# The GpSimd engine's hold step before each batch of row gathers, with its new SBUF scratch column, and a tidied memset of the ones column in the vector program

A Trainium2 kernel in raw Bass, reviewed for correctness before it was run.

## The reference

~~~python
import numpy as np
import jax
import jax.numpy as jnp
def _softmax(x, axis=-1):
    return jax.nn.softmax(x, axis=axis)
def _gelu(x):
    return jax.nn.gelu(x, approximate=True)
def _silu(x):
    return jax.nn.silu(x)
def _sigmoid(x):
    return jax.nn.sigmoid(x)
def _layernorm(x, axis=-1, eps=1e-05):
    m = jnp.mean(x, axis=axis, keepdims=True)
    v = jnp.var(x, axis=axis, keepdims=True)
    return (x - m) / jnp.sqrt(v + eps)
def _scatter_add(tgt, idx, src, axis=0):
    return tgt.at[idx].add(src)
def _segment_sum(src, seg, n):
    return jax.ops.segment_sum(src, seg, n)
kernel_name = 'mk_gnn_ffn_d1_gnn_r8_32ab7c'
def setup_inputs(seed: int=0):
    np.random.seed(seed)
    _w = jnp.asarray
    def _rec_inputs():
        import jax
        import jax.numpy as jnp
        _gk = jax.random.key(seed)
        x = -0.0002117 + 1 * jax.random.normal(jax.random.fold_in(_gk, 1), (12500, 256), jnp.float32)
        _s = jax.random.randint(jax.random.fold_in(_gk, 2), (100000,), 0, 12500, jnp.int32)
        _d = jax.random.randint(jax.random.fold_in(_gk, 3), (100000,), 0, 12500, jnp.int32)
        _loop = jnp.arange(12500, dtype=jnp.int32)
        src = jnp.concatenate([_s, _d, _loop])
        dst = jnp.concatenate([_d, _s, _loop])
        _o = jnp.argsort(dst, stable=True)
        src = src[_o]
        dst = dst[_o]
        return (x, src, dst)
    x, src, dst = _rec_inputs()
    def _L0_gnn_setup():
        import jax, jax.numpy as jnp
        import numpy as np
        N_NODES = 12500
        N_EDGES = 400000
        D_IN = 256
        D_OUT = 256
        LEAKY_SLOPE = 0.01
        key = jax.random.key(seed)
        ks = jax.random.split(key, 8)
        s_in = 1.0 / np.sqrt(D_IN)
        s_out = 1.0 / np.sqrt(D_OUT)
        return {'features': jax.random.normal(ks[0], (N_NODES, D_IN), dtype=jnp.float32), 'indices': jax.random.randint(ks[1], (2, N_EDGES), 0, N_NODES, dtype=jnp.int64), 'W_layer': jax.random.uniform(ks[2], (D_OUT, D_IN), jnp.float32, -s_in, s_in), 'b_layer': jax.random.uniform(ks[3], (D_OUT,), jnp.float32, -s_in, s_in), 'w_a1': jax.random.uniform(ks[4], (1, D_OUT), jnp.float32, -s_out, s_out), 'b_a1': jax.random.uniform(ks[5], (1,), jnp.float32, -s_out, s_out), 'w_a2': jax.random.uniform(ks[6], (1, D_OUT), jnp.float32, -s_out, s_out), 'b_a2': jax.random.uniform(ks[7], (1,), jnp.float32, -s_out, s_out)}
    _L0_gnn_all = _L0_gnn_setup()
    _L0_gnn_in = {k: v for k, v in _L0_gnn_all.items() if k in ('W_layer', 'b_layer', 'w_a1', 'b_a1', 'w_a2', 'b_a2')}
    del _L0_gnn_all
    def _L0_ffn_setup():
        import jax, jax.numpy as jnp
        import numpy as np
        B, N, D = (16, 512, 256)
        NUM_EXPERTS, TOP_K, HEADS = (4, 2, 4)
        N_EDGES = 131072
        LN_EPS = 1e-05
        def _layernorm(x, g, b):
            mu = x.mean(-1, keepdims=True)
            var = ((x - mu) ** 2).mean(-1, keepdims=True)
            return (x - mu) * jax.lax.rsqrt(var + LN_EPS) * g + b
        def _forward(x, edge_index, W_gat, att_src, att_dst, b_gat, ln_gamma, ln_beta, W1, b1, W2, b2):
            Bc, Nc, Dc = x.shape
            M = Bc * Nc
            x_flat = x.reshape(M, Dc)
            h = (x_flat @ W_gat).reshape(M, HEADS, NUM_EXPERTS)
            loops = jnp.arange(M, dtype=edge_index.dtype)
            src = jnp.concatenate([edge_index[0], loops])
            dst = jnp.concatenate([edge_index[1], loops])
            a_src = (h * att_src).sum(-1)
            a_dst = (h * att_dst).sum(-1)
            e = jax.nn.leaky_relu(a_src[src] + a_dst[dst], negative_slope=0.2)
            e_max = jax.ops.segment_max(e, dst, num_segments=M)
            ee = jnp.exp(e - e_max[dst])
            denom = jax.ops.segment_sum(ee, dst, num_segments=M)
            alpha = ee / (denom[dst] + 1e-16)
            msg = h[src] * alpha[:, :, None]
            agg = jax.ops.segment_sum(msg, dst, num_segments=M).reshape(M, HEADS * NUM_EXPERTS) + b_gat
            scores = _layernorm(agg, ln_gamma, ln_beta).reshape(M, HEADS, NUM_EXPERTS).mean(1)
            scores = scores.reshape(Bc, Nc, NUM_EXPERTS)
            topk_s, topk_i = jax.lax.top_k(scores, TOP_K)
            w = jax.nn.softmax(topk_s, axis=-1)
            out = jnp.zeros_like(x)
            for ei in range(NUM_EXPERTS):
                g = jnp.where(topk_i == ei, w, 0.0).sum(-1)
                hh = jax.nn.gelu(x @ W1[ei] + b1[ei], approximate=False)
                out = out + g[..., None] * (hh @ W2[ei] + b2[ei])
            return out
        key = jax.random.key(seed)
        ks = jax.random.split(key, 8)
        s = 0.05
        return {'x': jax.random.normal(ks[0], (B, N, D), jnp.float32), 'W_gat': jax.random.normal(ks[1], (D, HEADS * NUM_EXPERTS), jnp.float32) * s, 'att_src': jax.random.normal(ks[2], (HEADS, NUM_EXPERTS), jnp.float32) * s, 'att_dst': jax.random.normal(ks[3], (HEADS, NUM_EXPERTS), jnp.float32) * s, 'b_gat': jnp.zeros((HEADS * NUM_EXPERTS,), jnp.float32), 'ln_gamma': jnp.ones((HEADS * NUM_EXPERTS,), jnp.float32), 'ln_beta': jnp.zeros((HEADS * NUM_EXPERTS,), jnp.float32), 'W1': jax.random.normal(ks[4], (NUM_EXPERTS, D, 2 * D), jnp.float32) * s, 'b1': jnp.zeros((NUM_EXPERTS, 2 * D), jnp.float32), 'W2': jax.random.normal(ks[5], (NUM_EXPERTS, 2 * D, D), jnp.float32) * s, 'b2': jnp.zeros((NUM_EXPERTS, D), jnp.float32), 'edge_index': jax.random.randint(ks[6], (2, N_EDGES), 0, B * N, jnp.int32)}
    _L0_ffn_all = _L0_ffn_setup()
    _L0_ffn_in = {k: v for k, v in _L0_ffn_all.items() if k in ('W_gat', 'att_src', 'att_dst', 'b_gat', 'ln_gamma', 'ln_beta', 'W1', 'b1', 'W2', 'b2', 'edge_index')}
    del _L0_ffn_all
    return {'x': x, 'src': src, 'dst': dst, 'L0_gnn_W_layer': _L0_gnn_in['W_layer'], 'L0_gnn_b_layer': _L0_gnn_in['b_layer'], 'L0_gnn_w_a1': _L0_gnn_in['w_a1'], 'L0_gnn_b_a1': _L0_gnn_in['b_a1'], 'L0_gnn_w_a2': _L0_gnn_in['w_a2'], 'L0_gnn_b_a2': _L0_gnn_in['b_a2'], 'L0_ffn_W_gat': _L0_ffn_in['W_gat'], 'L0_ffn_att_src': _L0_ffn_in['att_src'], 'L0_ffn_att_dst': _L0_ffn_in['att_dst'], 'L0_ffn_b_gat': _L0_ffn_in['b_gat'], 'L0_ffn_ln_gamma': _L0_ffn_in['ln_gamma'], 'L0_ffn_ln_beta': _L0_ffn_in['ln_beta'], 'L0_ffn_W1': _L0_ffn_in['W1'], 'L0_ffn_b1': _L0_ffn_in['b1'], 'L0_ffn_W2': _L0_ffn_in['W2'], 'L0_ffn_b2': _L0_ffn_in['b2'], 'L0_ffn_edge_index': _L0_ffn_in['edge_index']}
def reference(x, src, dst, L0_gnn_W_layer, L0_gnn_b_layer, L0_gnn_w_a1, L0_gnn_b_a1, L0_gnn_w_a2, L0_gnn_b_a2, L0_ffn_W_gat, L0_ffn_att_src, L0_ffn_att_dst, L0_ffn_b_gat, L0_ffn_ln_gamma, L0_ffn_ln_beta, L0_ffn_W1, L0_ffn_b1, L0_ffn_W2, L0_ffn_b2, L0_ffn_edge_index):
    import jax
    import jax.numpy as jnp
    def _L0_gnn_ref(features, indices, W_layer, b_layer, w_a1, b_a1, w_a2, b_a2):
        import jax, jax.numpy as jnp
        import numpy as np
        N_NODES = 12500
        N_EDGES = 400000
        D_IN = 256
        D_OUT = 256
        LEAKY_SLOPE = 0.01
        n = features.shape[0]
        h = features @ W_layer.T + b_layer
        a1 = (h @ w_a1.T + b_a1)[:, 0]
        a2 = (h @ w_a2.T + b_a2)[:, 0]
        row = indices[0]
        col = indices[1]
        v = jax.nn.leaky_relu(a1[row] + a2[col], negative_slope=LEAKY_SLOPE)
        m = jax.ops.segment_max(v, row, num_segments=n)
        ev = jnp.exp(v - m[row])
        s = jax.ops.segment_sum(ev, row, num_segments=n)
        att = ev / s[row]
        out = jax.ops.segment_sum(att[:, None] * h[col], row, num_segments=n)
        return out
    def _L0_ffn_ref(x, W_gat, att_src, att_dst, b_gat, ln_gamma, ln_beta, W1, b1, W2, b2, edge_index):
        import jax, jax.numpy as jnp
        import numpy as np
        B, N, D = (16, 512, 256)
        NUM_EXPERTS, TOP_K, HEADS = (4, 2, 4)
        N_EDGES = 131072
        LN_EPS = 1e-05
        def _layernorm(x, g, b):
            mu = x.mean(-1, keepdims=True)
            var = ((x - mu) ** 2).mean(-1, keepdims=True)
            return (x - mu) * jax.lax.rsqrt(var + LN_EPS) * g + b
        def _forward(x, edge_index, W_gat, att_src, att_dst, b_gat, ln_gamma, ln_beta, W1, b1, W2, b2):
            Bc, Nc, Dc = x.shape
            M = Bc * Nc
            x_flat = x.reshape(M, Dc)
            h = (x_flat @ W_gat).reshape(M, HEADS, NUM_EXPERTS)
            loops = jnp.arange(M, dtype=edge_index.dtype)
            src = jnp.concatenate([edge_index[0], loops])
            dst = jnp.concatenate([edge_index[1], loops])
            a_src = (h * att_src).sum(-1)
            a_dst = (h * att_dst).sum(-1)
            e = jax.nn.leaky_relu(a_src[src] + a_dst[dst], negative_slope=0.2)
            e_max = jax.ops.segment_max(e, dst, num_segments=M)
            ee = jnp.exp(e - e_max[dst])
            denom = jax.ops.segment_sum(ee, dst, num_segments=M)
            alpha = ee / (denom[dst] + 1e-16)
            msg = h[src] * alpha[:, :, None]
            agg = jax.ops.segment_sum(msg, dst, num_segments=M).reshape(M, HEADS * NUM_EXPERTS) + b_gat
            scores = _layernorm(agg, ln_gamma, ln_beta).reshape(M, HEADS, NUM_EXPERTS).mean(1)
            scores = scores.reshape(Bc, Nc, NUM_EXPERTS)
            topk_s, topk_i = jax.lax.top_k(scores, TOP_K)
            w = jax.nn.softmax(topk_s, axis=-1)
            out = jnp.zeros_like(x)
            for ei in range(NUM_EXPERTS):
                g = jnp.where(topk_i == ei, w, 0.0).sum(-1)
                hh = jax.nn.gelu(x @ W1[ei] + b1[ei], approximate=False)
                out = out + g[..., None] * (hh @ W2[ei] + b2[ei])
            return out
        return _forward(x, edge_index, W_gat, att_src, att_dst, b_gat, ln_gamma, ln_beta, W1, b1, W2, b2)
    edge_index = jnp.stack([src, dst])
    x = x + _L0_gnn_ref(_layernorm(x, axis=-1), edge_index, L0_gnn_W_layer, L0_gnn_b_layer, L0_gnn_w_a1, L0_gnn_b_a1, L0_gnn_w_a2, L0_gnn_b_a2)
    x = x + _L0_ffn_ref(_layernorm(x, axis=-1)[None], L0_ffn_W_gat, L0_ffn_att_src, L0_ffn_att_dst, L0_ffn_b_gat, L0_ffn_ln_gamma, L0_ffn_ln_beta, L0_ffn_W1, L0_ffn_b1, L0_ffn_W2, L0_ffn_b2, L0_ffn_edge_index)[0]
    return x
_drawn_inputs = setup_inputs
def setup_inputs(seed=0):
    import zlib
    import numpy as np
    out = dict(_drawn_inputs(seed))
    spreads = {'L0_ffn_b_gat': (0.0, 0.1),
     'L0_ffn_ln_gamma': (1.0, 0.2),
     'L0_ffn_ln_beta': (0.0, 0.1),
     'L0_ffn_b1': (0.0, 0.1),
     'L0_ffn_b2': (0.0, 0.1)}
    factors = {}
    for name, (base, spread) in spreads.items():
        noise = np.random.default_rng([zlib.crc32(name.encode()), seed]).standard_normal(out[name].shape)
        drawn = base * np.exp(spread * noise) if base else spread * noise
        out[name] = jnp.asarray(drawn.astype(out[name].dtype))
    for name, factor in factors.items():
        out[name] = (out[name] * factor).astype(out[name].dtype)
    return out
~~~

## The kernel before

This version passed the check below.

Parts that the change does not touch are left out, as marked.

~~~python
from contextlib import ExitStack, contextmanager
import numpy as np
import concourse.bass as bass
from concourse import mybir
FP32 = mybir.dt.float32
I32 = mybir.dt.int32
ALU = mybir.AluOpType
ACT = mybir.ActivationFunctionType
AX = mybir.AxisListType
P = 128
NODES = 12500
D = 256
TILES = -(-NODES // P)
PADDED = TILES * P
LAST = NODES - (TILES - 1) * P
W = 2048
HEADER_PARTS = 125
HEADERS = NODES // HEADER_PARTS
EXPERTS, HEADS, HID = 4, 4, 512
HE = HEADS * EXPERTS
EPS = 1e-5
BIG = 1e30
TAG = 0x20000000
TAG_FLOAT = float(np.array([TAG], np.int32).view(np.float32)[0])
LOW = (1 << 14) - 1
PAD_ROW = PADDED - 1
GW_IN = 24
ROW = D + 2
U = 16
# ... lines 30 to 37 left out
GNN = Graph(212500, U)
GATE = Graph(131072, U)
# ... lines 40 to 47 left out
    def n(self):
        return self.base + self.local
@contextmanager
def loop(eng, count, *tallies):
    starts = [t.n for t, _ in tallies]
    with eng.Fori(0, count) as i:
        for (t, per), s in zip(tallies, starts):
            t.base, t.local = s + i * per, 0
        yield i
    for (t, per), s in zip(tallies, starts):
        assert t.local == per, (t.local, per)
        t.base, t.local = s + count * per, 0
def halves(v, j):
    x = v.rearrange("p (x b l) -> p x b l", b=2, l=1 << j)
    return x[:, :, 0, :], x[:, :, 1, :]
def turn_buffers():
    c, order = 0, []
    for k in range(1, 11):
        c = (c + k) % 2
    c = (c + 1 + 11) % 2
    for k in range(12, 19):
        c = (c + 1) % 2
        order.append(c)
        c = (c + 1 + (k - 12)) % 2
        order.append(c)
        c = (c + 1 + 10) % 2
    order.append(c)
    return order
def program(nc, a, out, consts):
    ctx = ExitStack()
    with ctx:
        def sb(name, shape, dt=FP32):
            return ctx.enter_context(nc.sbuf_tensor(name, shape, dt))
        def sem(name):
            return ctx.enter_context(nc.semaphore(name))
        def dram(name, shape, dt=FP32):
            return nc.dram_tensor(name, shape, dt, kind="Internal").ap()
        h_table = dram("h_table", (PADDED, ROW))
        stash = dram("stash", (GNN.steps // 8, P, 8, D))
        x1_rows = dram("x1_rows", (PADDED, D))
        xT_tiles = dram("xT_tiles", (TILES, P, 2 * P))
        gate_table = dram("gate_table", (PADDED, GW_IN))
        y_rows = dram("y_rows", (PADDED, EXPERTS * D))
        gnn_blocks = dram("gnn_blocks", (P, GNN.jj), I32)
        gate_blocks = dram("gate_blocks", (P, GATE.jj), I32)
        gate_blocks_f = dram("gate_blocks_f", (1, GATE.q))
        last_steps = dram("last_steps", (TILES, 1), I32)
        R1 = sb("R1", [P, GATE.q * GW_IN])
        WK = sb("WK", [P, 17552])
        FK = sb("FK", [P, GATE.q])
        FI = sb("FI", [P, GATE.q])
        S, E, A = WK[:, 0:4112], WK[:, 4112:11792], WK[:, 11792:17552]
        sort_bufs = [S[:, 0:W], S[:, W:2 * W]]
        spare = E[:, 0:1024]
        XR = R1[:, 0:TILES * D].rearrange("p (t d) -> p t d", d=D)
        ACC = R1[:, 0:TILES * 257].rearrange("p (t d) -> p t d", d=257)
        G = R1[:, :].rearrange("p (q w) -> p q w", w=GW_IN)
        KS = A[:, 0:GNN.q]
        GI, GR = A[:, GNN.q:2 * GNN.q], A[:, 2 * GNN.q:3 * GNN.q]
        ident, iota_row = sb("ident", [P, P]), sb("iota_row", [P, P])
        signs, part_id = sb("signs", [P, 8]), sb("part_id", [P, 1])
        stat = sb("stat", [P, TILES, 2])
        rstd, shift = sb("rstd", [P, TILES]), sb("shift", [P, TILES])
        eps = sb("eps", [P, 1])
        att, att_prod = sb("att", [P, 2, HE]), sb("att_prod", [P, 2, HE])
        gate_w = sb("gate_w", [P, 2, GW_IN])
        idx_slots = sb("idx_slots", [P, U], I32)
        col, row, carry = sb("col", [P, 2]), sb("row", [1, 2 * P]), sb("carry", [1, P + 1])
        ccol = sb("ccol", [P, 1])
        ps = ctx.enter_context(nc.psum_tensor("ps", [P, 8 * 512], FP32))
        nb = A[:, GNN.q:]
        xn = [nb[:, s * 256:(s + 1) * 256] for s in range(2)]
        xT = [nb[:, 512 + s * 256:768 + s * 256] for s in range(2)]
        lin = [nb[:, 1024 + s * 258:1024 + (s + 1) * 258] for s in range(2)]
        w_nat = nb[:, 1540:2052].rearrange("p (k d) -> p k d", k=2)
        wa = nb[:, 2052:2056].rearrange("p (k w) -> p k w", k=2)
        bcol = nb[:, 2056:2058]
        ba = nb[0:1, 2058:2060]
        proj = nb[:, 2400:2916].rearrange("p (k n) -> p k n", k=2)
        bias_row, ones_row = nb[0:1, 2916:3174], nb[0:1, 3400:3528]
        bn = E[:, 1024:1024 + 6 * TILES].rearrange("p (t s) -> p t s", s=6)
        psT = [ps[:, 2048 + s * 512:2048 + s * 512 + 256] for s in range(2)]
        psL = [ps[:, 3072 + s * 512:3072 + s * 512 + 258] for s in range(2)]
        consts_in, w_in = sem("consts_in"), sem("w_in")
        x_in = [sem(f"x_in{c}") for c in range(7)]
        filled, keys_in = sem("filled"), sem("keys_in")
        dve_done, to_turn, turned = sem("dve_done"), sem("to_turn"), sem("turned")
        stat_ready, std_ready = sem("stat_ready"), sem("std_ready")
        prep_turned, prep_copied, proj_ready = sem("prep_turned"), sem("prep_copied"), sem("proj_ready")
        xn_ready, xn_turned, xT_ready = sem("xn_ready"), sem("xn_turned"), sem("xT_ready")
        lin_ready, lin_copied = sem("lin_ready"), sem("lin_copied")
        rows_out = [sem(f"rows_out{s}") for s in range(2)]
        xT_out = [sem(f"xT_out{s}") for s in range(2)]
        stashed = [sem(f"stashed{h}") for h in range(2)]
        rows_in = [sem(f"rows_in{h}") for h in range(4)]
        a_kept = sem("a_kept")
        idx_ready, idx_staged = sem("idx_ready"), sem("idx_staged")
        landed = [sem(f"landed{s}") for s in range(U)]
        rows_kept = sem("rows_kept")
        blocks_ready, blocks_out, blocks_in = sem("blocks_ready"), sem("blocks_out"), sem("blocks_in")
        hot_ready, summed, added = sem("hot_ready"), sem("summed"), sem("added")
        ones_set = sem("ones_set")
        xg_in = [sem(f"xg_in{s}") for s in range(2)]
        xg_last = sem("xg_last")
        xg_used, x1_ready, x1_out = sem("xg_used"), sem("x1_ready"), sem("x1_out")
        gate_w_in, gate_w_ready = sem("gate_w_in"), sem("gate_w_ready")
        weights_in = sem("weights_in")
        xe_in = [sem(f"xe_in{s}") for s in range(2)]
        hid_ready, gelu_done = sem("hid_ready"), sem("gelu_done")
        y_ready, y_copied = sem("y_ready"), sem("y_copied")
        y_out = [sem(f"y_out{s}") for s in range(2)]
        exp_ready, exp_done = sem("exp_ready"), sem("exp_done")
        agg_ready, agg_done = sem("agg_ready"), sem("agg_done")
        gate_in, gates_need = sem("gate_in"), sem("gates_need")
        fin_in = [sem(f"fin_in{s}") for s in range(4)]
        fin_ready = sem("fin_ready")
        fin_out = [sem(f"fin_out{s}") for s in range(4)]
        block = ctx.enter_context(nc.Block())
        NP2 = TILES // 2
        GNN_KEPT = 2 * GNN.steps // U
        GATE_KEPT = 2 * GATE.steps // U
        GNN_HOTS = GNN.steps + 8
        g_scan = [R1[:, i * GNN.q:(i + 1) * GNN.q] for i in range(16)]
        a12 = R1[:, 14 * GNN.q:16 * GNN.q].rearrange("p (q w) -> p q w", w=2)
        f_scan = [WK[:, i * GATE.q:(i + 1) * GATE.q] for i in range(13)]
        first_rows = R1[:, 0:U * ROW].rearrange("p (s w) -> p s w", w=ROW)
        gbuf = [v.rearrange("p (s w) -> p s w", w=257) for v in
                (S[:, 0:U * 257], R1[:, TILES * 257:TILES * 257 + U * 257])]
        hot = E[:, 0:U * P].rearrange("p (s n) -> p s n", n=P)
        blk_row = E[0:1, 2048:2048 + GNN.q]
        gate_slots = WK[:, 16400:16400 + U * GW_IN].rearrange("p (s w) -> p s w", w=GW_IN)
        xin = [E[:, 4096 + s * 1792:4096 + (s + 1) * 1792].rearrange("p (t d) -> p t d", d=D)
               for s in range(2)]
        w1 = WK[:, 0:4096].rearrange("p (k f) -> p k f", k=2)
        w2 = WK[:, 4096:8192].rearrange("p (c d) -> p c d", d=D)
# ... lines 183 to 185 left out
        b2_all = WK[:, 15360:16384].rearrange("p (e d) -> p e d", e=EXPERTS)
        b1_cols = sb("b1_cols", [P, 16])
        keep, block_rows = f_scan[11], f_scan[12]
        last_col, last_row = sb("last_col", [P, 1], I32), sb("last_row", [1, TILES], I32)
        def tiles_of(first, n):
            return WK[:, first:first + TILES * n].rearrange("p (t n) -> p t n", n=n)
# ... lines 192 to 197 left out
        GROUPS = TILES // 2
        @block.sync
        def _(sp):
# ... lines 201 to 212 left out
            for c in range(7):
                n = 14 if c < 6 else 13
                sp.dma_start(XR[:, 14 * c:14 * c + n, :], x_tiles[:, 14 * c:14 * c + n, :]).then_inc(x_in[c], 16)
            sp.dma_start(XR[0:LAST, TILES - 1, :], a["x"][(TILES - 1) * P:, :]).then_inc(x_in[6], 16)
# ... lines 217 to 249 left out
            def rows_back(n, h):
                sp.dma_start(gbuf[h // 2][:, 8 * (h % 2):8 * (h % 2) + 8, 0:D],
                             stash[bass.ds(n, 1)].rearrange("o p s d -> p (o s) d")).then_inc(rows_in[h], 16)
            for h in range(4):
# ... lines 254 to 284 left out
                sp.dma_start(w1[:, k, :].rearrange("p (e f) -> p e f", e=EXPERTS),
                             a["W1"].rearrange("e (k p) f -> k p e f", p=P)[k]).then_inc(weights_in, 16)
            sp.dma_start(w2, a["W2"].rearrange("e f d -> (e f) d").rearrange("(c p) d -> p c d", p=P)).then_inc(weights_in, 16)
            sp.dma_start(b1_cols[:, :], a["b1"].rearrange("e f -> (e f)").rearrange("(c p) -> p c", p=P),
                         allow_slow_non_contiguous=True).then_inc(weights_in, 16)
            sp.dma_start(b2_all.rearrange("p e d -> p (e d)"),
                         a["b2"].rearrange("e d -> (e d)").partition_broadcast(P)).then_inc(weights_in, 16)
            def load_xe(g, s):
                sp.dma_start(xe[:, s].rearrange("p t k n -> p t (k n)"),
                             xT_tiles[bass.ds(g * 2, 2), :, :].rearrange("t p n -> p t n")).then_inc(xe_in[s], 16)
            def store_y(g, s):
                sp.dma_start(y_rows[bass.ds(g * 2 * P, 2 * P), :].rearrange("(t p) n -> p t n", p=P),
                             ystage[:, s].rearrange("p t e d -> p t (e d)")).then_inc(y_out[s], 16)
            load_xe(0, 0)
            load_xe(1, 1)
            def next_group(g, s, load):
                sp.wait_ge(y_copied, (g + 1) * EXPERTS)
                store_y(g, s)
                if load:
                    load_xe(g + 2, s)
            with sp.Fori(0, GROUPS // 2 - 1) as i:
                for s in range(2):
                    next_group(i * 2 + s, s, True)
            next_group(GROUPS - 3, 0, True)
            next_group(GROUPS - 2, 1, False)
            next_group(GROUPS - 1, 0, False)
            sp.wait_ge(blocks_ready, 2)
            sp.dma_start(gate_blocks, f_scan[11][:, 0:GATE.jj].bitcast(I32)).then_inc(gate_in, 16)
            sp.wait_ge(gate_in, 16)
            sp.dma_start(f_scan[12][0:1, :].bitcast(I32), gate_blocks.rearrange("p (o j) -> o (p j)", o=1)).then_inc(gate_in, 16)
            sp.wait_ge(blocks_ready, 3)
            sp.dma_start(gate_blocks_f, f_scan[11][0:1, :]).then_inc(gate_in, 16)
            sp.wait_ge(gate_in, 48)
            sp.wait_ge(blocks_ready, 4)
            sp.dma_start(block_rows, gate_blocks_f[0, :].partition_broadcast(P)).then_inc(gate_in, 16)
            sp.wait_ge(blocks_ready, 5)
            for ap_, name in ((gat_bias, "b_gat"), (gamma, "ln_gamma"), (beta, "ln_beta")):
                sp.dma_start(ap_, a[name].partition_broadcast(P)).then_inc(gates_need, 16)
            sp.dma_start(last_steps, last_col[0:TILES, :],
                         allow_slow_non_contiguous=True).then_inc(gate_in, 16)
            sp.wait_ge(gate_in, 80)
            sp.dma_start(last_row[:, :], last_steps.rearrange("t o -> o t"),
                         allow_slow_non_contiguous=True).then_inc(gate_in, 16)
            for s in range(2):
                sp.wait_ge(y_out[s], 16 * (GROUPS // 2 + (1 - s)))
            sp.wait_ge(blocks_ready, 6)
            def load_mix(t, s):
                sp.dma_start(yin[:, s, :], y_rows[bass.ds(t * P, P), :]).then_inc(fin_in[s], 16)
                sp.dma_start(x1in[:, s, :], x1_rows[bass.ds(t * P, P), :]).then_inc(fin_in[s], 16)
            for s in range(4):
                load_mix(s, s)
            with sp.Fori(0, 23) as i:
                for s in range(4):
                    sp.wait_ge(fin_out[s], 16 * (i + 1))
                    load_mix(4 * i + 4 + s, s)
            for s in range(2):
                sp.wait_ge(fin_out[s], 16 * 24)
                load_mix(96 + s, s)
        @block.gpsimd
        def _(pool):
            r, c = (sort_bufs[i].bitcast(I32) for i in range(2))
            pool.memset(r, PAD_ROW).then_inc(filled, 1)
            pool.memset(c, 1).then_inc(filled, 1)
            pool.wait_ge(filled, 2)
            pool.memset(c[0:HEADER_PARTS, 1700:1700 + HEADERS], 0).then_inc(filled, 1)
            pool.memset(XR[:, TILES - 1, :], 0.0).then_inc(filled, 1)
            staged = Tally(idx_staged, 2 * GNN.steps // U)
            held = pool.alloc_register("held")
            pool.reg_mov(held, 0)
            def hold():
                pool.reg_add(held, held, 1)
            kept = Tally(rows_kept)
            slots_used = [0]
            def gather(s, table, dest):
                pool.indirect_dma_start(dest, None, table,
                                        bass.IndirectOffsetOnAxis(ap=idx_slots[:, s:s + 1], axis=0)
                                        ).then_inc(landed[s], 16)
            def gather_resident(g, table, idx, slot, dest):
                turns = g.steps // U
                base = slots_used[0]
                def keep(i, h):
                    for s in range(8 * h, 8 * h + 8):
                        pool.wait_ge(landed[s], (i + 1 + base) * 16)
                    return kept.add(pool.tensor_copy(dest(i, h), slot(h)))
                def stage(i, h):
                    pool.wait_ge(idx_staged, staged.add(pool.tensor_copy(
                        idx_slots[:, 8 * h:8 * h + 8], idx[:, bass.ds(i * U + 8 * h, 8)])))
                    hold()
                    for s in range(8 * h, 8 * h + 8):
                        gather(s, table, slot(h)[:, s - 8 * h] if len(slot(h).shape) == 3 else slot(h)[:, s - 8 * h:s - 8 * h + 1])
                for h in range(2):
                    stage(0, h)
                with loop(pool, turns - 1, (staged, 2), (kept, 2)) as i:
                    for h in range(2):
                        pool.wait_ge(rows_kept, keep(i, h))
                        stage(i + 1, h)
                for h in range(2):
                    keep(turns - 1, h)
                slots_used[0] += turns
            for s in range(2):
                pool.wait_ge(rows_out[s], 16 * NP2)
            def first_half(i, h, first):
                pool.wait_ge(idx_staged, 2 * i + h + 1)
                if not first:
                    pool.wait_ge(stashed[h], i * 16)
                    pool.wait_ge(a_kept, 2 * i + h - 1)
                hold()
                for s in range(8 * h, 8 * h + 8):
                    gather(s, h_table, first_rows[:, s, :])
            for h in range(2):
                first_half(0, h, True)
            with pool.Fori(1, GNN.steps // U) as i:
                for h in range(2):
                    first_half(i, h, False)
            slots_used[0] += GNN.steps // U
            for s in range(2):
                pool.wait_ge(rows_out[s], 16 * 2 * NP2)
            pool.wait_ge(x1_out, 16 * 7)
            pool.wait_ge(xn_ready, 2 * TILES)
            pool.memset(R1[:, GATE.steps * GW_IN:], 0.0)
            gather_resident(GATE, gate_table, FI.bitcast(I32),
                            lambda h: gate_slots[:, 8 * h:8 * h + 8, :],
                            lambda i, h: G[:, bass.ds(i * U + 8 * h, 8), :])
        @block.scalar
        def _(act):
            act.wait_ge(stat_ready, 1)
            act.activation(rstd[:, :], stat[:, :, 1], ACT.Sqrt, bias=eps[:, :]).then_inc(std_ready, 1)
            for k in range(4):
                act.wait_ge(prep_turned, 4)
                act.copy(proj[:, k % 2, (k // 2) * P:(k // 2 + 1) * P], ps[:, 2048 + k * P:2048 + (k + 1) * P]).then_inc(prep_copied, 1)
            act.wait_ge(prep_turned, 5)
            for kd in range(2):
                act.copy(proj[:, kd, D:D + 2], ps[:, 2560 + 2 * kd:2562 + 2 * kd]).then_inc(prep_copied, 1)
            act.copy(bias_row[0:1, D:D + 2], ps[0:1, 3072:3074]).then_inc(prep_copied, 1)
            def node_linear(phase, src):
                base, width = phase * TILES, (258, GW_IN)[phase]
                act.wait_ge(std_ready, 2 + 2 * phase)
                def pair(i, first):
# ... lines 423 to 493 left out
            def store(t, s, rows=P):
                act.wait_ge(fin_ready, t + 1)
                o = out[bass.ds(t * P, P), :] if rows == P else out[(TILES - 1) * P:, :]
                act.dma_start(o, mixed[0:rows, s, :]).then_inc(fin_out[s], 16)
            with act.Fori(0, 24) as i:
# ... lines 499 to 502 left out
            for s in range(4):
                act.wait_ge(fin_out[s], 16 * (25 if s < 2 else 24))
        @block.vector
        def _(dve):
# ... lines 507 to 518 left out
            for c in range(7):
                dve.wait_ge(x_in[c], 16 if c < 6 else 32)
                with loop(dve, 2, (done, 7)) as i:
                    for s in range(7):
# ... lines 523 to 545 left out
            def sort(g):
                cur = [0]
                n = g.edges // (HEADER_PARTS if g is GNN else P)
                parts = HEADER_PARTS if g is GNN else P
                r, c = (sort_bufs[i].bitcast(I32) for i in range(2))
                link(dve.tensor_scalar(c[0:parts, 0:n], c[0:parts, 0:n], 1, None, ALU.add))
# ... lines 552 to 578 left out
                for k in range(12, 19):
                    flip(k, ask)
                    m = k - 12
                    for h in range(2):
# ... lines 583 to 587 left out
                        done.add(dve.tensor_tensor(olo, lo, sv, ALU.min))
                        link(dve.tensor_tensor(ohi, lo, sv, ALU.max), ask if m == 0 and h else None)
                    cur[0] = 1 - cur[0]
                    for mm in range(m - 1, -1, -1):
                        stage(mm, None if mm else ask)
                    answer(2)
                    o = sort_bufs[1 - cur[0]]
# ... lines 595 to 598 left out
                    for j in range(9, -1, -1):
                        stage(j, ask if k == 18 and j == 0 else None)
                answer(2)
            def spread(g, keys):
# ... lines 603 to 608 left out
                for bit in range(6, -1, -1):
                    by = 1 << bit
                    mask, moving = bufs[0], bufs[1]
                    at = 2 if at != 2 else 3
                    new = bufs[at]
                    link(dve.tensor_scalar(mask, cu, 31 - 21 - bit, 31, ALU.logical_shift_left, ALU.arith_shift_right))
                    link(dve.tensor_tensor(moving, cu, mask, ALU.bitwise_and))
                    link(dve.tensor_tensor(new, cu, moving, ALU.bitwise_xor))
                    o = new if bit else keys.bitcast(I32)
                    if not bit:
                        link(dve.tensor_copy(o[:, 0:by], new[:, 0:by]))
# ... lines 620 to 637 left out
            gather_index(GNN, KS, GI, E, lambda ins: ins.then_inc(idx_ready, 1))
            link(dve.memset(a12[:, GNN.steps:, :], 0.0))
            r, c = (sort_bufs[i].bitcast(I32) for i in range(2))
            link(dve.memset(r, PAD_ROW))
            link(dve.memset(c, 1))
            dve.memset(c[0:HEADER_PARTS, 1024:1024 + HEADERS], 0).then_inc(filled, 4)
            dve.wait_ge(filled, 8)
            dve.wait_ge(keys_in, 96)
            sort(GATE)
            spread(GATE, FK[:, :])
            gather_index(GATE, FK[:, :], FI[:, :], E, link)
            dve.wait_ge(gate_w_in, 48)
            for w in range(2):
                link(dve.tensor_tensor(att_prod[:, :, :], gate_w[:, :, 0:HE], att[:, w:w + 1, :].broadcast_to([P, 2, HE]), ALU.mult))
                link(dve.tensor_reduce(gate_w[:, :, HE + 4 * w:HE + 4 * w + 4],
                                       att_prod[:, :, :].rearrange("p k (h e) -> p k h e", e=EXPERTS), AX.X, ALU.add))
            dve.engine_nop().then_inc(gate_w_ready, 1)
            def to_scan(g, dest, source=None):
                answer()
                link(dve.tensor_copy(dest, ps[:, 0:g.q]))
            def seg_scan(res, d0, d1, op0, op1, neutral, reverse=False):
                v = (lambda z: z[:, ::-1]) if reverse else (lambda z: z)
                end = 0 if reverse else res.shape[1] - 1
                link(dve.tensor_tensor_scan(v(res), v(d0), v(d1), neutral, op0, op1))
                link(dve.tensor_reduce(col[:, 1:2], d0, AX.X, ALU.min))
                link(dve.tensor_copy(col[:, 0:1], res[:, end:end + 1]), ask)
                answer()
                link(dve.tensor_copy(row[:, :], ps[0:1, 0:2 * P]))
                start = P if reverse else 0
                link(dve.memset(carry[0:1, start:start + 1], neutral))
                o = carry[0:1, 0:P] if reverse else carry[0:1, 1:P + 1]
                link(dve.tensor_tensor_scan(v(o), v(row[:, P:2 * P]), v(row[:, 0:P]), neutral, op0, op1), ask)
                answer()
                link(dve.tensor_copy(ccol[:, :], ps[:, 0:1]))
                link(dve.tensor_tensor_scan(v(res), v(d0), v(d1), ccol[:, :], op0, op1))
            def next_first(dest, flags, after):
                n = flags.shape[1]
                link(dve.tensor_scalar(dest[:, 0:n - 1], flags[:, 1:n], -BIG, None, ALU.mult))
                link(dve.tensor_copy(col[:, 0:1], flags[:, 0:1]), ask)
                answer()
                link(dve.memset(carry[0:1, P - 1:P], after))
                link(dve.tensor_copy(carry[0:1, 0:P - 1], ps[0:1, 1:P]), ask)
                answer()
                link(dve.tensor_scalar(dest[:, n - 1:n], ps[:, 0:1], -BIG, None, ALU.mult))
            def block_of_steps(g, keys_f, dest, tmp):
                link(dve.tensor_reduce(tmp[:, 0:g.jj], keys_f.rearrange("p (j n) -> p j n", n=P), AX.X, ALU.max))
                link(dve.tensor_scalar(tmp[:, 0:g.jj].bitcast(I32), tmp[:, 0:g.jj].bitcast(I32), 21, 127,
                                       ALU.logical_shift_right, ALU.bitwise_and))
                dve.tensor_scalar(dest[:, 0:g.jj].bitcast(I32), tmp[:, 0:g.jj].bitcast(I32), TILES - 1, None,
                                  ALU.min).then_inc(blocks_ready, 1)
            def marks_of(g, kf, tmp, head, edge, reset, nhead, reset_next):
                link(dve.tensor_scalar(tmp.bitcast(I32), kf.bitcast(I32), TAG | LOW, None, ALU.bitwise_and))
                link(dve.tensor_scalar(head, tmp, TAG_FLOAT, None, ALU.is_equal))
                link(dve.tensor_scalar(edge, tmp, TAG_FLOAT, None, ALU.is_gt if g is GNN else ALU.is_ge))
                link(dve.tensor_scalar(reset, head, -BIG, None, ALU.mult))
                link(dve.tensor_scalar(nhead, head, -1.0, 1.0, ALU.mult, ALU.add))
                next_first(reset_next, head, 1.0)
            KF, HD, ED, RS, RN, NH, VF, VF2, V2, MF, MB, T1, T2 = g_scan[0:13]
            dve.wait_ge(a_kept, GNN_KEPT)
            for h in range(2):
                dve.wait_ge(stashed[h], 16 * (GNN.steps // U))
            link(dve.engine_nop(), ask)
            to_scan(GNN, KF)
            marks_of(GNN, KF, T1, HD, ED, RS, NH, RN)
            block_of_steps(GNN, KF, MF, MB)
            link(dve.tensor_scalar(T1.bitcast(I32), KS.bitcast(I32), 14, 127, ALU.logical_shift_right, ALU.bitwise_and))
            link(dve.tensor_copy(GR, T1.bitcast(I32)))
            for v in gbuf:
                link(dve.memset(v[:, :, D], 1.0)) if v is gbuf[0] else None
            dve.wait_ge(blocks_out, 16)
            link(dve.engine_nop(), ask)
            to_scan(GNN, VF)
            link(dve.engine_nop(), ask)
            to_scan(GNN, VF2)
            def attention(slope, head_v, edge, reset, nhead, reset_next, a_dst_in, a_src_in,
                          adst, v2, mf, mb, t1, out_exp, count):
                link(dve.tensor_tensor(t1, head_v, a_dst_in, ALU.mult))
                seg_scan(adst, nhead, t1, ALU.mult, ALU.add, 0.0)
                link(dve.tensor_scalar(v2, edge, 1.0, BIG, ALU.subtract, ALU.mult))
                link(dve.tensor_tensor(t1, a_src_in, edge, ALU.mult))
                link(dve.tensor_tensor(v2, v2, t1, ALU.add))
                seg_scan(mf, reset, v2, ALU.add, ALU.max, -BIG)
                seg_scan(mb, reset_next, mf, ALU.add, ALU.max, -BIG, reverse=True)
                link(dve.tensor_tensor(mb, mb, adst, ALU.add))
                link(dve.scalar_tensor_tensor(mf, mb, slope, mb, ALU.mult, ALU.max))
                link(dve.tensor_tensor(v2, v2, adst, ALU.add))
                link(dve.scalar_tensor_tensor(mb, v2, slope, v2, ALU.mult, ALU.max))
                dve.tensor_tensor(t1, mb, mf, ALU.subtract).then_inc(exp_ready, 1)
                dve.wait_ge(exp_done, count)
                link(dve.tensor_tensor(out_exp, out_exp, edge, ALU.mult), ask)
            attention(0.01, HD, ED, RS, NH, RN, VF, VF2, VF, V2, MF, MB, T1, T2, 1)
            answer()
            link(dve.tensor_copy(KS.rearrange("p (k j) -> p j k", j=GNN.jj),
                                 ps[:, 0:GNN.q].rearrange("p (j k) -> p j k", k=P)))
            link(dve.memset(gbuf[1][:, :, D], 1.0))
            dve.engine_nop().then_inc(ones_set, 1)
            link(dve.memset(R1[:, 0:TILES * 257], 0.0))
            hots, adds = Tally(hot_ready), Tally(added)
            adds.add(dve.memset(col[:, 0:1], 0.0), 8)
            dve.wait_ge(blocks_in, 16)
            def one_hots(half_first, h, weights=True):
                for s in range(8 * h, 8 * h + 8):
                    q = half_first + s - 8 * h
                    hots.add(dve.tensor_scalar(hot[:, s, :], iota_row[:, :], GR[:, bass.ds(q, 1)],
                                               KS[:, bass.ds(q, 1)], ALU.is_equal, ALU.mult))
            one_hots(0, 0)
            turns = GNN.steps // U
            with loop(dve, turns, (hots, U), (adds, U)) as i:
                _, blocks = nc.values_load_multi_w_load_instructions(
                    blk_row.bitcast(I32)[0:1, bass.ds(i * U, U)],
                    engines=[mybir.EngineType.DVE], min_val=0, max_val=TILES - 1,
                    skip_runtime_bounds_check_because="block_of_steps masks and clamps each to 0..TILES - 1")
                for h in range(2):
                    one_hots(i * U + 8 * (h + 1), 1 - h)
                    for s in range(8):
                        b = blocks[8 * h + s]
                        dve.wait_ge(summed, i * U + 8 * h + s + 1)
                        target = R1[:, bass.ds(b * 257, 257)]
                        dve.wait_ge(added, adds.add(dve.tensor_tensor(
                            target, target, ps[:, s * 512:s * 512 + 257], ALU.add)))
            rden = E[:, 3970:3970 + TILES]
            link(dve.tensor_scalar(rden, ACC[:, :, D], 1e-30, None, ALU.max))
            link(dve.reciprocal(rden, rden))
            used = Tally(xg_used)
            def residual(i, s):
                dve.wait_ge(xg_in[s], (i + 1) * 16)
                tiles = [14 * i + 7 * s + z for z in range(7)]
                x1 = [ACC[:, bass.ds(t, 1), 0:D].rearrange("p o d -> p (o d)") for t in tiles]
                for z, t in enumerate(tiles):
                    done.add(dve.scalar_tensor_tensor(x1[z], x1[z], rden[:, bass.ds(t, 1)], xin[s][:, z, :], ALU.mult, ALU.add))
                dve.wait_ge(dve_done, done.n)
                used.add(dve.memset(col[:, 0:1], 0.0))
                for z, t in enumerate(tiles):
                    done.add(dve.bn_stats(bn[:, bass.ds(t, 1), :].rearrange("p o s -> p (o s)"), x1[z]))
            with loop(dve, 6, (done, 28), (used, 2)) as i:
                for s in range(2):
# ... lines 774 to 817 left out
            for hd in range(HEADS):
# ... lines 819 to 823 left out
                link(dve.tensor_copy(G[:, :, HE + hd].rearrange("p (k j) -> p j k", j=GATE.jj),
                                     ps[:, 0:GATE.q].rearrange("p (j k) -> p j k", k=P)),
                     ask if hd < HEADS - 1 else None)
            for hd in range(HEADS):
                part = G[:, :, hd * 4:hd * 4 + 4]
# ... lines 829 to 904 left out
            def mix(t, s, n):
                dve.wait_ge(fin_in[s], 32 * n)
                for e in range(EXPERTS):
                    o = dve.scalar_tensor_tensor(mixed[:, s, :], yin[:, s, e * D:(e + 1) * D],
                                                 gates[:, bass.ds(t, 1), e:e + 1].rearrange("p o e -> p (o e)"),
                                                 x1in[:, s, :] if e == 0 else mixed[:, s, :], ALU.mult, ALU.add)
                    if e < EXPERTS - 1:
                        link(o)
                    else:
                        fins.add(o)
            with loop(dve, 24, (done, 12), (fins, 4)) as i:
# ... lines 916 to 920 left out
        def _(pe):
# ... lines 922 to 1008 left out
            with pe.Fori(0, GNN.steps // 32) as i:
                for s in range(32):
# ... lines 1011 to 1014 left out
                    pe.wait_ge(added, q + 1)
                    pe.matmul(ps[:, (s % 8) * 512:(s % 8) * 512 + 257], hot[:, s % U, :], gbuf[s // U][:, s % U, :],
                              start=True, stop=True).then_inc(summed, 1)
            pe.wait_ge(gate_w_ready, 1)
# ... lines 1019 to 1041 left out
            def group(g, s, first_group, i=None):
                for e in range(EXPERTS):
                    n = g * EXPERTS + e
                    if e < EXPERTS - 1:
                        hidden(n + 1, e + 1, s, first_group and e + 1 < 2)
                    elif i is not None:
                        pe.wait_ge(xe_in[1 - s], 16 * (i + 1 + s))
                        hidden(n + 1, 0, 1 - s, False)
# ... lines 1050 to 1073 left out
def shape_constants():
# ... lines 1075 to 1078 left out
    return {
        "ident": np.eye(P, dtype=np.float32),
        "iota_row": np.tile(part.astype(np.float32), (P, 1)),
# ... lines 1082 to 1085 left out
def kernel(**inputs):
# ... lines 1087 to 1090 left out
    for full, array in inputs.items():
# ... lines 1092 to 1094 left out
        a[name] = nc.dram_tensor(f"in_{name}", array.shape, mybir.dt.from_np(array.dtype), kind="ExternalInput").ap()
    for name, array in shape_constants().items():
        arrays[f"const_{name}"] = array
        consts[name] = nc.dram_tensor(f"const_{name}", array.shape, mybir.dt.from_np(array.dtype),
                                      kind="ExternalInput").ap()
    out = nc.dram_tensor("out", (NODES, D), FP32, kind="ExternalOutput").ap()
# ... lines 1101 to 1103 left out
~~~

## The change

Before each batch of eight indirect gathers, the GpSimd program waits on its semaphores and then runs one small instruction, `hold()`, so that the waits are taken before the gathers are issued. The new version makes that instruction a real engine operation: an add on a [128, 1] SBUF column called `waited`, set to zero once at the start, in place of an addition on a register. The vector program's loop over `gbuf`, which only ever acted on the first buffer, becomes a single memset.

~~~diff
--- before.py
+++ after.py
@@ -111,8 +111,9 @@
         eps = sb("eps", [P, 1])
         att, att_prod = sb("att", [P, 2, HE]), sb("att_prod", [P, 2, HE])
         gate_w = sb("gate_w", [P, 2, GW_IN])
         idx_slots = sb("idx_slots", [P, U], I32)
+        waited = sb("waited", [P, 1])
         col, row, carry = sb("col", [P, 2]), sb("row", [1, 2 * P]), sb("carry", [1, P + 1])
         ccol = sb("ccol", [P, 1])
         ps = ctx.enter_context(nc.psum_tensor("ps", [P, 8 * 512], FP32))
         nb = A[:, GNN.q:]
@@ -348,12 +349,11 @@
             pool.wait_ge(filled, 2)
             pool.memset(c[0:HEADER_PARTS, 1700:1700 + HEADERS], 0).then_inc(filled, 1)
             pool.memset(XR[:, TILES - 1, :], 0.0).then_inc(filled, 1)
             staged = Tally(idx_staged, 2 * GNN.steps // U)
-            held = pool.alloc_register("held")
-            pool.reg_mov(held, 0)
+            pool.memset(waited[:, :], 0.0)
             def hold():
-                pool.reg_add(held, held, 1)
+                pool.tensor_tensor(waited[:, :], waited[:, :], waited[:, :], ALU.add)
             kept = Tally(rows_kept)
             slots_used = [0]
             def gather(s, table, dest):
                 pool.indirect_dma_start(dest, None, table,
@@ -701,10 +701,9 @@
             marks_of(GNN, KF, T1, HD, ED, RS, NH, RN)
             block_of_steps(GNN, KF, MF, MB)
             link(dve.tensor_scalar(T1.bitcast(I32), KS.bitcast(I32), 14, 127, ALU.logical_shift_right, ALU.bitwise_and))
             link(dve.tensor_copy(GR, T1.bitcast(I32)))
-            for v in gbuf:
-                link(dve.memset(v[:, :, D], 1.0)) if v is gbuf[0] else None
+            link(dve.memset(gbuf[0][:, :, D], 1.0))
             dve.wait_ge(blocks_out, 16)
             link(dve.engine_nop(), ask)
             to_scan(GNN, VF)
             link(dve.engine_nop(), ask)
~~~

## The check

The check is the build for the chip, then a run in the instruction-level simulator with its race detector on. The run must end, and the outputs must be finite and agree with the reference within bounds. The ways it can end:

A. it passes
B. a data race: two accesses to the same memory (SBUF, PSUM or DRAM) that nothing orders, a PSUM bank conflict among them
C. a semaphore race: a wait that different increments can meet, or an increment or clear that is not ordered with a wait and can change what the wait sees
D. deadlock or hang: instructions wait on each other for ever, whether the build finds the cycle, the simulator stops, or the run times out
E. NaN or inf turns up in an output or on the way
F. wrong values: finite, but they differ from the reference by more than the check allows
G. a read of memory that was never written or still holds another tile's data, or an access out of bounds
H. the build refuses the kernel: no space, an operand or instruction that the hardware rules do not allow, or a check of the builder such as low-precision accumulation
I. the chip stops the program with an error

## The review, before the run

**Ones column.** The old loop called `link(dve.memset(v[:, :, D], 1.0))` only when `v is gbuf[0]`. The new line emits the same single linked instruction, so every `dve_done` count is unchanged. The second buffer still gets its ones at `link(dve.memset(gbuf[1][:, :, D], 1.0))`. Safe.

**Space.** `waited` takes 4 bytes per partition. If `A` holds three runs of `GNN.q`, then `GNN.q` is 1920, and the 16 `g_scan` runs put `R1` at 30720 columns, or 122880 bytes. `WK` is 70208 bytes, `FK` and `FI` together about 10240, and the small visible tensors about 5200. The total is near 208500 of the about 212,800 usable bytes, so the new column should fit.

**Operands.** `tensor_tensor` on GpSimd with fp32 SBUF operands is legal. All three operands are the same column, so quadrants and alignment agree. No PSUM is touched.

**Values.** The column is set to 0.0 and then doubled: 0 + 0 stays 0, with no NaN or overflow. Nothing else reads it. In program order the memset comes first, so no unwritten bytes are read.

**Semaphore counts.** Neither the old nor the new `hold()` increments anything. `staged`, `kept`, `landed` and the `idx_staged` targets are unchanged on every trip. No new wait exists, so no new deadlock is possible.

**Ordering on `waited`.** This is the doubtful place. The writers and readers are all GpSimd instructions:

- `pool.memset(waited[:, :], 0.0)`, with no `then_inc`.
- `pool.tensor_tensor(waited, waited, waited, ALU.add)`, with no `then_inc`. It runs twice per turn in the h_table phase (`first_half`) and twice per turn in `gather_resident`.

The first add reads what the memset wrote. Between them stand `rows_out[s] >= 16 * NP2` and `idx_staged >= 1`. The last Pool instruction to signal before that is the XR memset, the fourth `filled` increment, which precedes the memset of `waited`. No chain from those waits leads back to the completion of the memset.

Each later add both reads and overwrites the previous result. Between two adds of the `first_half` loop Pool issues eight gathers and waits on `idx_staged`, `stashed` and `a_kept`. Gather completions signal `landed`, but no semaphore is attached to the add itself. The first two holds, `first_half(0, 0, True)` and `first_half(0, 1, True)`, are separated only by eight gathers and a wait for `idx_staged >= 2`. That count comes from outside Pool in this phase and does not depend on the first add.

The register version had no such hazard, because `held` is no memory operand. The new one adds read-after-write and write-after-write pairs on SBUF, ordered by program order alone.

The rest of the Pool program and the vector program do not rely on program order within an engine. Pool waits for `filled >= 2` between `pool.memset(c, 1)` and the smaller memset into `c`, on the same partitions. The vector program links dependent operations, and its hot loop waits on `added` after each accumulate. The missing order here stands out against that discipline.

The defence is that each Q7 core serves the same 16 partitions of every instruction. The Trainium skill's GPSIMD Engine Reference states the stale-read hazard for partitions written by a different core, and every add stays within its own core's partitions. A detector that models this would accept the code. One that asks for a semaphore between any two overlapping engine accesses would report the memset against the first add, or one add against the next.

**Gather buffers.** `first_rows`, `idx_slots`, `gate_slots` and `G` keep their old waits. Safe as before.

Least trusted: the unsignalled memset of `waited` and the in-place add in `hold()`. Giving the memset and each add an increment, and waiting on it before the next add, would close the gap.

Chances: A 0.33, B 0.59, C 0.01, D 0.01, E 0.01, F 0.01, G 0.01, H 0.02, I 0.01.

Forecast: B.

## The result

The version failed with a data race.

~~~text
RaceCondition: Single-core race (core 0)
READ(waited) without proper synchronization with prior op WRITE(waited) which is Pool instruction #9, but this READ is only synchronized with Pool instructions through #8.
Prior Instruction I-494 :  PL Memset out=[dt.float32@waited_set:[[1, 128], [1, 1]]] mode=Const constant=0 
Current Instruction I-498 :  PL TensorTensor wait:S[idx_staged]>=1 out=[dt.float32@waited_set:[[1, 128], [1, 1]]] in=[dt.float32@waited_set:[[1, 128], [1, 1]], dt.float32@waited_set:[[1, 128], [1, 1]]] op=AluOpType.add 
~~~

## The repair

A later version passed the same check. Against the failing version:

~~~diff
--- before.py
+++ after.py
@@ -106,19 +106,19 @@
         GI, GR = A[:, GNN.q:2 * GNN.q], A[:, 2 * GNN.q:3 * GNN.q]
         ident, iota_row = sb("ident", [P, P]), sb("iota_row", [P, P])
         signs, part_id = sb("signs", [P, 8]), sb("part_id", [P, 1])
         stat = sb("stat", [P, TILES, 2])
         rstd, shift = sb("rstd", [P, TILES]), sb("shift", [P, TILES])
         eps = sb("eps", [P, 1])
         att, att_prod = sb("att", [P, 2, HE]), sb("att_prod", [P, 2, HE])
         gate_w = sb("gate_w", [P, 2, GW_IN])
         idx_slots = sb("idx_slots", [P, U], I32)
-        waited = sb("waited", [P, 1])
+        waited = sb("waited", [P, 1 + 2 * GNN.steps // U])
         col, row, carry = sb("col", [P, 2]), sb("row", [1, 2 * P]), sb("carry", [1, P + 1])
         ccol = sb("ccol", [P, 1])
         ps = ctx.enter_context(nc.psum_tensor("ps", [P, 8 * 512], FP32))
         nb = A[:, GNN.q:]
         xn = [nb[:, s * 256:(s + 1) * 256] for s in range(2)]
         xT = [nb[:, 512 + s * 256:768 + s * 256] for s in range(2)]
         lin = [nb[:, 1024 + s * 258:1024 + (s + 1) * 258] for s in range(2)]
         w_nat = nb[:, 1540:2052].rearrange("p (k d) -> p k d", k=2)
         wa = nb[:, 2052:2056].rearrange("p (k w) -> p k w", k=2)
@@ -338,63 +338,63 @@
                 for s in range(4):
                     sp.wait_ge(fin_out[s], 16 * (i + 1))
                     load_mix(4 * i + 4 + s, s)
             for s in range(2):
                 sp.wait_ge(fin_out[s], 16 * 24)
                 load_mix(96 + s, s)
         @block.gpsimd
         def _(pool):
             r, c = (sort_bufs[i].bitcast(I32) for i in range(2))
+            pool.memset(waited[:, :], 0.0)
             pool.memset(r, PAD_ROW).then_inc(filled, 1)
             pool.memset(c, 1).then_inc(filled, 1)
             pool.wait_ge(filled, 2)
             pool.memset(c[0:HEADER_PARTS, 1700:1700 + HEADERS], 0).then_inc(filled, 1)
             pool.memset(XR[:, TILES - 1, :], 0.0).then_inc(filled, 1)
             staged = Tally(idx_staged, 2 * GNN.steps // U)
-            pool.memset(waited[:, :], 0.0)
-            def hold():
-                pool.tensor_tensor(waited[:, :], waited[:, :], waited[:, :], ALU.add)
+            def hold(n):
+                pool.tensor_tensor(waited[:, bass.ds(n, 1)] if not isinstance(n, int) else waited[:, n:n + 1], waited[:, 0:1], waited[:, 0:1], ALU.add)
             kept = Tally(rows_kept)
             slots_used = [0]
             def gather(s, table, dest):
                 pool.indirect_dma_start(dest, None, table,
                                         bass.IndirectOffsetOnAxis(ap=idx_slots[:, s:s + 1], axis=0)
                                         ).then_inc(landed[s], 16)
             def gather_resident(g, table, idx, slot, dest):
                 turns = g.steps // U
                 base = slots_used[0]
                 def keep(i, h):
                     for s in range(8 * h, 8 * h + 8):
                         pool.wait_ge(landed[s], (i + 1 + base) * 16)
                     return kept.add(pool.tensor_copy(dest(i, h), slot(h)))
                 def stage(i, h):
                     pool.wait_ge(idx_staged, staged.add(pool.tensor_copy(
                         idx_slots[:, 8 * h:8 * h + 8], idx[:, bass.ds(i * U + 8 * h, 8)])))
-                    hold()
+                    pool.tensor_tensor(waited[:, 0:1], waited[:, 0:1], waited[:, 0:1], ALU.add)
                     for s in range(8 * h, 8 * h + 8):
                         gather(s, table, slot(h)[:, s - 8 * h] if len(slot(h).shape) == 3 else slot(h)[:, s - 8 * h:s - 8 * h + 1])
                 for h in range(2):
                     stage(0, h)
                 with loop(pool, turns - 1, (staged, 2), (kept, 2)) as i:
                     for h in range(2):
                         pool.wait_ge(rows_kept, keep(i, h))
                         stage(i + 1, h)
                 for h in range(2):
                     keep(turns - 1, h)
                 slots_used[0] += turns
             for s in range(2):
                 pool.wait_ge(rows_out[s], 16 * NP2)
             def first_half(i, h, first):
                 pool.wait_ge(idx_staged, 2 * i + h + 1)
                 if not first:
                     pool.wait_ge(stashed[h], i * 16)
                     pool.wait_ge(a_kept, 2 * i + h - 1)
-                hold()
+                hold(2 * i + h + 1)
                 for s in range(8 * h, 8 * h + 8):
                     gather(s, h_table, first_rows[:, s, :])
             for h in range(2):
                 first_half(0, h, True)
             with pool.Fori(1, GNN.steps // U) as i:
                 for h in range(2):
                     first_half(i, h, False)
             slots_used[0] += GNN.steps // U
             for s in range(2):
~~~

## Which parts matter

Each of these was run through the same check:

- only the part of the repair at lines 115 to 115 (from `waited = sb("waited", [P, 1])`) of the failing version: failed with a data race, as before
- only the part of the repair at lines 347 to 347 (from `pool.memset(r, PAD_ROW).then_inc(filled, 1)`) of the failing version: failed with a data race, as before
- only the part of the repair at lines 372 to 372 (from `hold()`) of the failing version: failed with a data race, as before
- the repair without its part at lines 115 to 115 (from `waited = sb("waited", [P, 1])`) of the failing version: was refused by the build ("IndexError: slice (Some(1), Some(2), None) for dimension 1 is out of range [0, 1] for [128, 1] /   line 344, in program: @block.gpsimd /   line 395, in _: first_half(0, h, True)")
- the repair without its part at lines 347 to 347 (from `pool.memset(r, PAD_ROW).then_inc(filled, 1)`) of the failing version: read memory that it had not written, or went out of bounds ("RuntimeError: Attempt to read data for sbuf tensor waited (id: 22) accessed memory that's uninitialized")

## Why

**The fault.** The new scratch column is written and read by GpSimd instructions with nothing the checker counts as order between them. The write is `pool.memset(waited[:, :], 0.0)`, which carries no `then_inc`. The read is the first `pool.tensor_tensor(waited[:, :], waited[:, :], waited[:, :], ALU.add)` in `hold()`.

**Order of events.** In the Pool program the memset into `XR` signals `filled`, and the memset of `waited` comes directly after it, unsignalled. Pool then waits for `rows_out[s]` and enters `first_half(0, 0, True)`. There it waits for `2 * i + h + 1 = 1` on `idx_staged`, and the failing add carries exactly that: `wait:S[idx_staged]>=1`.

The tool calls the memset Pool instruction #9 and says the read is synchronized only through #8. The printed code has no instruction between the XR memset and the memset of `waited`, so #8 is most likely the XR memset, the last one that signalled. Program order on one engine, with no signal after the write, did not satisfy the checker.

**The repair, first part.** `pool.memset(waited[:, :], 0.0)` moves ahead of `pool.memset(r, PAD_ROW).then_inc(filled, 1)`. Pool's own `pool.wait_ge(filled, 2)` then covers the two signalled memsets and, by the "through #8" rule, every earlier Pool instruction. This is a real order, not a way of hiding the access.

The new line alone failed as before. In that run the old memset was still in its place, with no signal after it. The repair without the new line read uninitialised memory, since the old memset was gone too.

**The repair, second part.** `hold(n)` reads column 0 and writes column `2 * i + h + 1`. Over the first phase n runs from 1 to `2 * GNN.steps // U`, which the new width `1 + 2 * GNN.steps // U` holds. No add of that phase then touches bytes that another add wrote, so that overlap is removed. The width only makes room: alone it left the race, and without it the build refused the slice for column 1.

**The second phase.** In `stage`, the add stays in place on column 0. The wait before it is for the increment of Pool's own `tensor_copy`, which comes after every earlier add in program order. Replacing `hold()` there spells out the same instruction on one column, because `hold` now takes an argument. That part alone left the race.

**No part in it.** The `gbuf[0]` memset in the vector program has nothing to do with the failure: it emits the same instruction as before, and the repair leaves it alone.

**Not settled.** The message names only the pair of memset and first add. No run moved the memset while keeping one shared column. By the checker's rule the second add, behind `idx_staged >= 2` only, looks equally unordered against the first, but that is not run. The messages of the partial runs that raced are not printed, so which pair each one met is unknown.

## On a chip

Only the checker's objection is shown, and harm on a chip is unlikely. The Trainium skill's GPSIMD Engine Reference gives the measured stale read for partitions that a different core wrote, while here each core returns to its own partitions; it does not expressly promise that a same-core read is safe. Even a stale value would reach no output, because the printed code reads `waited` only in `hold()`.

## The review in hindsight

The review named the fault and the letter. The deciding step was looking for a chain from the waits back to the memset: "The last Pool instruction to signal before that is the XR memset, the fourth `filled` increment, which precedes the memset of `waited`." The tool's "only synchronized with Pool instructions through #8" matches this. The review also set the missing signal against the waits that the same program uses elsewhere, which kept the argument about one core's own partitions from deciding the forecast.

There is one real flaw. Calling the pairs on `waited` "ordered by program order alone" treats both phases alike. In `gather_resident` the wait before the add is for the increment of Pool's own `tensor_copy`, issued after the earlier adds, so those adds are ordered by the checker's rule. The repair keeps that in-place add and passes. `pool.wait_ge(idx_staged, staged.add(pool.tensor_copy(` shows the difference, so the proposed increment on every add asks for more than that phase needs.

## What to carry to other kernels

When a register operation becomes an engine operation on memory, treat its operand as a new buffer and find a signalled order for each write and read of it, also within one engine. Follow each wait back to the last instruction on that engine whose increment the wait depends on; off TensorE, treat any engine operation on memory issued after it, with no explicit drain behind it, as unordered for the checker. An initialising memset placed ahead of instructions of the same engine whose increments are already waited on before the reads can take its order from that wait, as it did here, and giving each use its own output column, with an input column that no use writes, removes the overlap between uses.
